# A change to a kernel

A Trainium2 kernel in Tile for eight cores. Each change is traced through the code before it is run; then its result is given, and at the end why.

## The inputs

From the reference program:

~~~python
kernel_name = 'mk_xattn_seq_d2_seqx_r4_da6764'
~~~

The reference program's inputs, by name, type and shape, before any split over the cores:

~~~text
x: bfloat16 [8, 512, 256]
ctx_768: bfloat16 [8, 64, 192]
L0_xattn_ln1_w: bfloat16 [256]
L0_xattn_ln1_b: bfloat16 [256]
L0_xattn_ln2_w: bfloat16 [192]
L0_xattn_ln2_b: bfloat16 [192]
L0_xattn_ln3_w: bfloat16 [256]
L0_xattn_ln3_b: bfloat16 [256]
L0_xattn_Wq: bfloat16 [256, 256]
L0_xattn_Wkv: bfloat16 [192, 512]
L0_xattn_Wproj: bfloat16 [256, 256]
L0_xattn_bproj: bfloat16 [256]
L0_xattn_W1: bfloat16 [256, 1024]
L0_xattn_b1: bfloat16 [1024]
L0_xattn_W2: bfloat16 [1024, 256]
L0_xattn_b2: bfloat16 [256]
L1_xattn_Wq1: bfloat16 [256, 1024]
L1_xattn_Wk1: bfloat16 [256, 1024]
L1_xattn_Wv1: bfloat16 [256, 1024]
L1_xattn_Wo1: bfloat16 [1024, 256]
L1_xattn_bo1: bfloat16 [256]
L1_xattn_Wq2: bfloat16 [256, 1024]
L1_xattn_Wk2: bfloat16 [192, 1024]
L1_xattn_Wv2: bfloat16 [192, 1024]
L1_xattn_Wo2: bfloat16 [1024, 256]
L1_xattn_bo2: bfloat16 [256]
L1_xattn_Wp: bfloat16 [256, 2048]
L1_xattn_bp: bfloat16 [2048]
L1_xattn_Wf: bfloat16 [1024, 256]
L1_xattn_bf: bfloat16 [256]
L1_xattn_g1: bfloat16 [256]
L1_xattn_b1: bfloat16 [256]
L1_xattn_g2: bfloat16 [256]
L1_xattn_b2: bfloat16 [256]
L1_xattn_g3: bfloat16 [256]
L1_xattn_b3: bfloat16 [256]
~~~

## The kernel

This version passes the check below. Parts that the changes do not touch are left out, as marked.

~~~python
from types import SimpleNamespace
from concourse import mybir
from concourse.libnrt import (
    PhysicalAddress,
    get_dma_mask_from_physical,
    logical_to_physical_core_id,
)
from concourse.masks import make_identity
BF = mybir.dt.bfloat16
F32 = mybir.dt.float32
AF = mybir.ActivationFunctionType
ALU = mybir.AluOpType
AX = mybir.AxisListType
CORES = ("core_a", "core_b", "hbm")
# ... lines 15 to 21 stand in the diff
    return {"x": (CORES, None, None), "ctx_768": (CORES, None, None)}
def run(gen):
    for _ in gen:
        pass
def steps(gen, n):
    for _ in range(n):
        if next(gen, "end") == "end":
            return False
    return True
def seq(*gens):
    for g in gens:
        yield from g
def call(f, *a):
    f(*a)
    yield
def weave(a, b, ratio=1.0):
    acc = 0.0
    for _ in a:
        acc += ratio
        n, acc = int(acc), acc - int(acc)
        steps(b, n)
        yield
    yield from b
def kernel(tc, ins, outs):
    nc = tc.nc
    out = outs[0]
    pe, act, dve, pool, sp = nc.tensor, nc.scalar, nc.vector, nc.gpsimd, nc.sync
    with (
        tc.sbuf_pool(name="const", bufs=1) as cp,
        tc.sbuf_pool(name="w", bufs=1) as wp,
        tc.sbuf_pool(name="work", bufs=1) as sb,
        tc.sbuf_pool(name="small", bufs=4) as sm,
        tc.psum_pool(name="psum", bufs=1) as pp,
        tc.manual_schedule(engines={mybir.EngineType.Pool, mybir.EngineType.SP}),
    ):
        def ps(kind, which, shape, dt=F32):
            tag = kind + str(which)
            return pp.tile(shape, dt, name=tag, tag=tag)
        mhalf = cp.tile([128, 4], F32, name="mhalf")
        dve.memset(mhalf[:], -0.5)
        warm = cp.tile([128, 1], F32, name="warm")
        act.activation(warm[:], mhalf[:, 0:1], AF.Exp)
        ident = cp.tile([128, 128], BF, name="ident")
        make_identity(nc, ident[:])
        mask = cp.tile([128, 8], BF, name="mask")
        dve.memset(mask[:], 1.0)
        pool.affine_select(out=mask[:], in_=mask[:], pattern=[[-16, 8]], compare_op=ALU.is_ge, fill=0.0, base=0, channel_multiplier=1)
        pool.affine_select(out=mask[:], in_=mask[:], pattern=[[16, 8]], compare_op=ALU.is_ge, fill=0.0, base=15, channel_multiplier=-1)
        ones = cp.tile([128, 1], BF, name="ones")
        dve.memset(ones[:], 1.0)
        x_in = sb.tile([128, NC, D], BF, name="x_in")
        xv = ins["x"][0, :, :].rearrange("(c p) d -> p c d", p=128)
        ctx = sb.tile([64, 192], BF, name="ctx")
        v2rows = cp.tile([4, 96], BF, name="v2rows")
        vec_groups = (
            (("L0_xattn_ln1_w", 2), ("L0_xattn_ln1_b", 2)),
            (("L0_xattn_ln3_w", 2), ("L0_xattn_ln3_b", 2), ("L0_xattn_b1", 8), ("L1_xattn_g1", 2), ("L1_xattn_b1", 2)),
            (("L1_xattn_g2", 2), ("L1_xattn_b2", 2), ("L1_xattn_g3", 2), ("L1_xattn_b3", 2), ("L1_xattn_bp", 16)),
        )
        vrows, vtile, vcol = [], [], {}
        for gi, group in enumerate(vec_groups):
# ... lines 83 to 89 left out
        def load_vec(name):
            gi, r, k = vcol[name]
            sp.dma_start(out=vrows[gi][r:r + k, :], in_=ins[name][:].rearrange("(r p) -> r p", p=128))
# ... lines 93 to 95 left out
        def load_w(name, p):
# ... lines 97 to 99 left out
            sp.dma_start(out=t[:], in_=src[:, :].rearrange("(k p) m -> p k m", p=p))
            return t
        bias_bc = {}
        def load_bc(name):
            t = cp.tile([128, D], BF, name="bb_" + name)
            sp.dma_start(out=t[:], in_=ins[name][None, :].to_broadcast([128, D]))
            bias_bc[name] = t
        sp.dma_start(out=x_in[:, 0:2], in_=xv[:, 0:2])
        sp.dma_start(out=ctx[:], in_=ins["ctx_768"][0, :, :])
        load_vecs(0)
        sp.dma_start(out=x_in[:, 2:4], in_=xv[:, 2:4])
        sp.dma_start(out=v2rows[0:2, :], in_=ins["L0_xattn_ln2_w"][:].rearrange("(r p) -> r p", p=96))
        sp.dma_start(out=v2rows[2:4, :], in_=ins["L0_xattn_ln2_b"][:].rearrange("(r p) -> r p", p=96))
        Wkv = load_w("L0_xattn_Wkv", 96)
        Wq = load_w("L0_xattn_Wq", 128)
        Wproj = load_w("L0_xattn_Wproj", 128)
        load_bc("L0_xattn_bproj")
        W1 = load_w("L0_xattn_W1", 128)
        load_vecs(1)
        load_bc("L0_xattn_b2")
        W2 = load_w("L0_xattn_W2", 128)
        Wk2 = load_w("L1_xattn_Wk2", 96)
        Wq2 = load_w("L1_xattn_Wq2", 128)
        load_bc("L1_xattn_bo1")
        Wk1 = load_w("L1_xattn_Wk1", 128)
        Wq1 = load_w("L1_xattn_Wq1", 128)
        Wv1 = load_w("L1_xattn_Wv1", 128)
        load_vecs(2)
        Wv2 = load_w("L1_xattn_Wv2", 96)
        Wo1 = load_w("L1_xattn_Wo1", 128)
        load_bc("L1_xattn_bo2")
        Wo2 = load_w("L1_xattn_Wo2", 128)
        load_bc("L1_xattn_bf")
        Wp = load_w("L1_xattn_Wp", 128)
        Wf = load_w("L1_xattn_Wf", 128)
        vbd0 = cp.tile([128, 8, 34], BF, name="vbd0")
        dve.memset(vbd0[:], 0.0)
        dve.memset(vbd0[0:64, :, 16:17], 1.0)
        dve.memset(vbd0[64:128, :, 33:34], 1.0)
        vbd2 = cp.tile([128, 8, 130], BF, name="vbd2")
        dve.memset(vbd2[:], 0.0)
        dve.memset(vbd2[0:64, :, 64:65], 1.0)
        dve.memset(vbd2[64:128, :, 129:130], 1.0)
        kbd2 = sb.tile([128, 8, 128], BF, name="kbd2")
        dve.memset(kbd2[:], 0.0)
        def build_vecs(gi, which):
            n = vrows[gi].shape[0]
            t = ps("m", which, [128, n], BF)
            pe.transpose(t[:], vrows[gi][:], ident[0:n, 0:n])
            dve.tensor_copy(vtile[gi][:], t[:])
        def col(name, i):
            gi, r, _ = vcol[name]
            return vtile[gi][:, r + i:r + i + 1]
        def rows_norm(dst, src, n, npart):
            st = sm.tile([npart, n, 6], F32, name="st", tag="st%d" % npart)
            mv = sm.tile([npart, n, 2], F32, name="mv", tag="mv%d" % npart)
            rs = sm.tile([npart, n], F32, name="rs", tag="rs%d" % npart)
            for c in range(n):
                dve.bn_stats(st[:, c], src(c))
                dve.bn_aggr(mv[:, c], st[:, c])
            dve.tensor_scalar(out=rs[:], in0=mv[:, :, 1], scalar1=EPS, scalar2=None, op0=ALU.add)
# ... lines 161 to 188 stand in the diff
                yield
        def token_tile(name, tag, bufs):
            return sb.tile([128, NC, D], F32, name=name, tag=tag, bufs=bufs)
        def feat_tile(name, n, tag, bufs):
            return sb.tile([128, n, T], BF, name=name, tag=tag, bufs=bufs)
        yT = sb.tile([96, 2, 2, 64], BF, name="yT")
        cT = sb.tile([96, 2, 2, 64], BF, name="cT")
        kbd0 = sb.tile([128, 2, 8, 64], BF, name="kbd0")
        vecs2 = cp.tile([96, 4], F32, name="vecs2")
        def ctx_branch():
            v2ps = ps("o", 1, [96, 4], BF)
            pe.transpose(v2ps[:], v2rows[:], ident[0:4, 0:4])
            dve.tensor_copy(vecs2[:], v2ps[:])
            yn = sb.tile([64, 192], BF, name="yn")
            rows_norm(lambda c: yn[:], lambda c: ctx[:], 1, 64)
            cps = ps("m", 1, [96, 2, 2, 64], BF)
            for k in range(2):
                pe.transpose(cps[:, 0, k], yn[:, k * 96:(k + 1) * 96], ident[0:64, 0:64])
                pe.transpose(cps[:, 1, k], ctx[:, k * 96:(k + 1) * 96], ident[0:64, 0:64])
            yield
            for k in range(2):
                act.activation(yT[:, k], cps[:, 0, k][:, None, :].to_broadcast([96, 2, 64]), AF.Identity, bias=vecs2[:, 2 + k:3 + k], scale=vecs2[:, k:k + 1])
            for r in range(2):
                act.copy(cT[:, :, r], cps[:, 1])
            yield
            kps = ps("s", 1, [128, 2, 64])
            for m in range(2):
                for k in range(2):
                    pe.matmul(kps[:, m], lhsT=Wkv[:, k, m * 128:(m + 1) * 128], rhs=yT[:, k, 0], start=k == 0, stop=k == 1)
            for m in range(2):
                dve.tensor_tensor(
                    out=kbd0[:, m],
                    in0=kps[:, m][:, None, :].to_broadcast([128, 8, 64]),
                    in1=mask[:][:, :, None].to_broadcast([128, 8, 64]),
                    op=ALU.mult,
                )
            yield
            vp0 = ps("o", 1, [128, 8, 2, 16])
            for k in range(2):
                pe.matmul(vp0[:].rearrange("p a b c -> p (a b c)"), lhsT=yT[:, k].rearrange("p a b -> p (a b)"), rhs=Wkv[:, k, 256:512], start=k == 0, stop=k == 1)
            act.copy(vbd0[0:64, :, 0:16], vp0[0:64, :, 0])
            act.copy(vbd0[64:128, :, 17:33], vp0[64:128, :, 1])
            yield
        Mx = cp.tile([128, 2, 8, 128], BF, name="Mx")
        WqT = sb.tile([128, 8, D], BF, name="WqT", tag="P", bufs=3)
        def fold_keys(w):
            kp2 = ps("s", w, [128, 8, 64])
            for m in range(8):
                for k in range(2):
                    pe.matmul(kp2[:, m], lhsT=Wk2[:, k, m * 128:(m + 1) * 128], rhs=cT[:, k, 0], start=k == 0, stop=k == 1)
            act.copy(kbd2[0:64, :, 0:64], kp2[0:64])
            dve.tensor_copy(kbd2[64:128, :, 64:128], kp2[64:128])
        def fold_wq(w, m):
            wt = ps("s", w, [128, 4, D], BF)
            for u in range(4):
                for k in range(2):
                    pe.transpose(wt[:, u, k * 128:(k + 1) * 128], Wq2[:, k, (m + u) * 128:(m + u + 1) * 128], ident[:])
            act.copy(WqT[:, m:m + 2], wt[:, 0:2])
            dve.tensor_copy(WqT[:, m + 2:m + 4], wt[:, 2:4])
        def fold_mx(w, m):
            mp = ps("s", w, [128, 2, 4, 128])
            for k in range(2):
                for u in range(4):
                    pe.matmul(mp[:, k, u], lhsT=WqT[:, m + u, k * 128:(k + 1) * 128], rhs=kbd2[:, m + u], start=True, stop=True)
            act.copy(Mx[:, 0, m:m + 4], mp[:, 0])
            dve.tensor_copy(Mx[:, 1, m:m + 4], mp[:, 1])
        def fold_v(w):
            vp2 = ps("s", w, [128, 2, 4, 2, 64])
            for h in range(2):
                for k in range(2):
                    pe.matmul(vp2[:, h].rearrange("p a b c -> p (a b c)"), lhsT=cT[:, k].rearrange("p a b -> p (a b)"), rhs=Wv2[:, k, h * 512:(h + 1) * 512], start=k == 0, stop=k == 1)
                act.copy(vbd2[0:64, 4 * h:4 * h + 4, 0:64], vp2[0:64, h, :, 0])
                dve.tensor_copy(vbd2[64:128, 4 * h:4 * h + 4, 65:129], vp2[64:128, h, :, 1])
        rden = cp.tile([128, 3, 64], F32, name="rden")
        flag = cp.tile([1, 1], mybir.dt.int32, name="flag")
# ... lines 264 to 270 stand in the diff
            dve.tensor_reduce(out=bad[:], in_=cl[:], op=ALU.max, axis=AX.XY)
            dve.tensor_copy(mybad[:], bad[:].to_broadcast([128, 2]))
        def count_bad():
            fp = ps("m", 0, [1, 16])
            pe.matmul(fp[:], lhsT=ones[:], rhs=allbad[:].rearrange("p r f -> p (r f)"), start=True, stop=True)
            n = sm.tile([1, 1], F32, name="nbad", tag="nbad", bufs=1)
            dve.tensor_reduce(out=n[:], in_=fp[:], op=ALU.add, axis=AX.X)
            dve.tensor_copy(flag[:], n[:])
        def shifted_exp(terms, g, scale, dst):
            s = ps("s", 0, [128, 512])
            w = 512 // len(terms)
            for i, pairs in enumerate(terms):
                for k, (l, r) in enumerate(pairs):
                    pe.matmul(s[:, i * w:(i + 1) * w], lhsT=l, rhs=r, start=k == 0, stop=k == len(pairs) - 1)
# ... lines 285 to 293 stand in the diff
                pe.transpose(tp[:, b], pb[:, b * 128:(b + 1) * 128], ident[:])
            if len(dst.shape) == 4:
                dve.tensor_copy(dst, tp[:].rearrange("p (a b) q -> p a b q", b=2))
# ... lines 297 to 309 stand in the diff
            xTa = feat_tile("xTa", 2, "xT", 3)
# ... lines 311 to 342 stand in the diff
                    dve.reciprocal(r, o[:, :, 16])
                    on = sm.tile([128, 16, 16], BF, name="on0", tag="on0")
                    dve.tensor_tensor(out=on[:], in0=o[:, :, 0:16], in1=r[:, :, None].to_broadcast([128, 16, 16]), op=ALU.mult)
# ... lines 346 to 372 stand in the diff
            oT = feat_tile("oT", 8, "oT", 2)
            v1 = sb.tile([128, NC, 16, 65], BF, name="v1", tag="v1")
# ... lines 375 to 388 stand in the diff
                    pe.matmul(v[:].rearrange("p a b -> p (a b)"), lhsT=xTc[:, k, c * 128:(c + 1) * 128], rhs=Wv1[:, k, g * 512:(g + 1) * 512], start=k == 0, stop=k == 1)
                if eng is act:
                    act.copy(v1[:, c, 8 * g:8 * g + 8, 0:64], v[:])
# ... lines 392 to 427 stand in the diff
                    P = scores(m, h)
                    yield
                    for e in extra.get(m, ()):
                        e()
                        yield
                    if prev is not None:
                        pv(m - 1, h, prev)
                        yield
                    prev = P
# ... lines 437 to 443 stand in the diff
            def ln_g2(h):
# ... lines 445 to 517 stand in the diff
        ov = out[:, :, :].rearrange("r (c p) d -> p c r d", p=128)
        every = sb.tile([128, NC, 8, D], BF, name="every")
        def again():
# ... lines 521 to 543 stand in the diff
                    cc.remote_dma_broadcast_einops(every[:, c], yo[:, c], remote_sem=cc.sems[c], repeat="R p f -> S p R f")
                for c in range(NC):
                    cc.wait_inc(cc.sems[c], 16, acquire=[every[:, c]])
            for c in range(NC):
                sp.dma_start(out=ov[:, c], in_=every[:, c])
        f = stages(False)
# ... lines 550 to 557 stand in the diff
        steps(B, 1)
        steps(ctxg, 1)
        steps(A, 1)
        run(ctxg)
        steps(A, 2)
        steps(B, 2)
        build_vecs(1, 1)
        steps(A, 2)
        steps(B, 2)
        steps(A, 2)
        fold_keys(0)
        steps(A, 1)
        steps(B, 2)
        fold_wq(0, 0)
        steps(A, 1)
        steps(A, 1)
        steps(B, 2)
        steps(A, 1)
        steps(B, 1)
        steps(A, 2)
        fold_wq(1, 4)
        steps(B, 1)
        steps(A, 1)
        steps(B, 2)
        steps(A, 1)
# ... lines 583 to 590 stand in the diff
            for g in range(2):
                f.proj_v(c, g, "mo"[g], 0, (act, dve)[g])
        steps(B, 1)
        fold_mx(0, 0)
        fold_mx(1, 4)
        fold_v(0)
# ... lines 597 to 617 stand in the diff
                me = arm.pa.phys
                dst = logical_to_physical_core_id(arm.logical - rank, arm.node_id_4, trn_type="TRN2")
                pa = PhysicalAddress.from_phys(dst)
                mask = get_dma_mask_from_physical(me, dst)
                cc.remote_dma(every[:, c, rank], yo[:, c], remote_sem=cc.sems[c], pid=pa.pnc, routing_id=arm.pa.rid, dma_engine_mask=mask)
# ... lines 623 to 647 stand in the diff
~~~

## The check

Each version is built for the chip and then run in the instruction-level simulator with its race detector on. The run must end, and the outputs must be finite and agree with the reference within bounds. A version can fail by a data race, a semaphore race, a deadlock, NaN or inf, wrong values, a read of memory that it has not written, or a refusal by the build. The simulator fills memory that was never written with NaN and refuses most reads of bytes that still belong to an earlier tile. Tile gives a tile its slot at its first write; tiles of one tag take their slots in the order in which the code first writes them, while other ready work may be reordered; a deadlock over slots is found when the kernel is built.

## Change 1, to the kernel above

~~~diff
--- before.py
+++ after.py
@@ -15,7 +15,6 @@
 GROUP = [list(range(8))]
 EPS = 1e-5
 T = 512
-H = 256
 NC = 4
 D = 256
 def input_shard_spec():
@@ -161,28 +160,30 @@
             pool.tensor_tensor(out=rs[:], in0=rs[:], in1=mhalf[0:npart, 0:n], op=ALU.pow)
             for c in range(n):
                 dve.tensor_scalar(out=dst(c), in0=src(c), scalar1=mv[:, c, 0:1], scalar2=rs[:, c:c + 1], op0=ALU.subtract, op1=ALU.mult)
-        def toks(h):
-            return slice(h * H, (h + 1) * H)
+        class Group:
+            def __init__(self, c0, n, w):
+                self.c0, self.n, self.w, self.W = c0, n, w, n * 128
+                self.chunks = range(c0, c0 + n)
+                self.toks = slice(c0 * 128, (c0 + n) * 128)
         def layernorm_T(x, xT, h, gname, bname, after=None):
-            xn = sm.tile([128, 2, D], BF, name="xn", tag="xn", bufs=2)
-            rows_norm(lambda c: xn[:, c], lambda c: x[:, 2 * h + c], 2, 128)
+            xn = sm.tile([128, h.n, D], BF, name="xn", tag="xn", bufs=3)
+            rows_norm(lambda c: xn[:, c], lambda c: x[:, h.c0 + c], h.n, 128)
             if after is not None:
                 after()
             yield
-            tp = ps("m", h, [128, 2, H], BF)
-            for c in range(2):
+            tp = ps("m", h.w, [128, 2, h.W], BF)
+            for c in range(h.n):
                 for k in range(2):
                     pe.transpose(tp[:, k, c * 128:(c + 1) * 128], xn[:, c, k * 128:(k + 1) * 128], ident[:])
-            act.activation(xT[:, 0, toks(h)], tp[:, 0], AF.Identity, bias=col(bname, 0), scale=col(gname, 0))
-            dve.tensor_scalar(out=xT[:, 1, toks(h)], in0=tp[:, 1], scalar1=col(gname, 1), scalar2=col(bname, 1), op0=ALU.mult, op1=ALU.add)
+            act.activation(xT[:, 0, h.toks], tp[:, 0], AF.Identity, bias=col(bname, 0), scale=col(gname, 0))
+            dve.tensor_scalar(out=xT[:, 1, h.toks], in0=tp[:, 1], scalar1=col(gname, 1), scalar2=col(bname, 1), op0=ALU.mult, op1=ALU.add)
             yield
         def residual(res, x, h, bias):
-            for c in (2 * h, 2 * h + 1):
+            for c in h.chunks:
                 pool.tensor_tensor(out=res[:, c], in0=x[:, c], in1=bias_bc[bias][:], op=ALU.add)
         def out_proj(xo, lhsT, W, nk, res, h):
-            for u in range(2):
-                c = 2 * h + u
-                y = ps("om"[u], h, [128, D])
+            for c in h.chunks:
+                y = ps("om"[(c - h.c0) % 2], h.w, [128, D])
                 for k in range(nk):
                     pe.matmul(y[:], lhsT=lhsT[:, k, c * 128:(c + 1) * 128], rhs=W[:, k, :], start=k == 0, stop=k == nk - 1)
                 dve.tensor_tensor(out=xo[:, c], in0=y[:], in1=res[:, c], op=ALU.add)
@@ -264,7 +265,7 @@
         mybad = cp.tile([128, 2], BF, name="mybad")
         allbad = cp.tile([128, 8, 2], BF, name="allbad")
         def check_range():
-            cl = sm.tile([128, 3, 64], F32, name="cl", tag="cl", bufs=1)
+            cl = sm.tile([128, 3, 64], F32, name="cl", tag="xn", bufs=3)
             bad = sm.tile([128, 1], F32, name="bad", tag="bad", bufs=1)
             dve.tensor_scalar(out=cl[:], in0=rden[:], scalar1=1e-20, scalar2=1e20, op0=ALU.max, op1=ALU.min)
             dve.tensor_tensor(out=cl[:], in0=cl[:], in1=rden[:], op=ALU.not_equal)
@@ -285,9 +286,9 @@
             sv = s[:].rearrange("p (g k) -> p g k", g=g)
             mx = sm.tile([128, g], F32, name="mx", tag="mx", bufs=1)
             dve.tensor_reduce(out=mx[:], in_=sv, op=ALU.max, axis=AX.X)
-            sd = sm.tile([128, 512], F32, name="sd", tag="sd", bufs=1)
+            sd = sm.tile([128, 512], F32, name="sd", tag="gs", bufs=2)
             dve.tensor_tensor(out=sd[:].rearrange("p (g k) -> p g k", g=g), in0=sv, in1=mx[:][:, :, None].to_broadcast([128, g, 512 // g]), op=ALU.subtract)
-            pb = sm.tile([128, 512], BF, name="pb", tag="pb", bufs=1)
+            pb = sm.tile([128, 512], BF, name="pb", tag="xn", bufs=3)
             act.activation(pb[:], sd[:], AF.Exp, scale=scale)
             tp = ps("s", 1, [128, 4, 128], BF)
             for b in range(4):
@@ -297,13 +298,19 @@
             else:
                 dve.tensor_copy(dst, tp[:])
         last = {}
+        GA, GB = Group(0, 2, 0), Group(2, 2, 1)
+        G1, G2 = Group(2, 1, 1), Group(3, 1, 0)
         def stages(safe):
             def inv(i, o, n):
                 if safe:
                     return sm.tile([128, n], F32, name="rs%d" % i, tag="rs%d" % i)[:]
                 return rden[:, i, o:o + n]
+            def inv1(h, m):
+                if safe:
+                    return sm.tile([128, h.n, 2], F32, name="rs1", tag="rs1")[:]
+                return rden[:, 1].rearrange("p (c m u) -> p c m u", c=NC, m=8)[:, h.c0:h.c0 + h.n, m]
             x1 = token_tile("x1", "xo", 2)
-            res0 = token_tile("res0", "res", 2)
+            res0 = token_tile("res0", "res", 3)
             qT0 = feat_tile("qT0", 2, "oT0", 2)
             P0 = feat_tile("P0", 8, "Px", 1)
             oT0 = feat_tile("oT0", 2, "oT0", 2)
@@ -311,32 +318,31 @@
             def ln1(h):
                 yield from layernorm_T(x_in, xTa, h, "L0_xattn_ln1_w", "L0_xattn_ln1_b")
             def l0_attn(h):
-                q = ps("m", h, [128, 2, H])
+                q = ps("m", h.w, [128, 2, h.W])
                 for m in range(2):
                     for k in range(2):
-                        pe.matmul(q[:, m], lhsT=Wq[:, k, m * 128:(m + 1) * 128], rhs=xTa[:, k, toks(h)], start=k == 0, stop=k == 1)
-                dve.tensor_copy(qT0[:, 0, toks(h)], q[:, 0])
-                act.copy(qT0[:, 1, toks(h)], q[:, 1])
+                        pe.matmul(q[:, m], lhsT=Wq[:, k, m * 128:(m + 1) * 128], rhs=xTa[:, k, h.toks], start=k == 0, stop=k == 1)
+                dve.tensor_copy(qT0[:, 0, h.toks], q[:, 0])
+                act.copy(qT0[:, 1, h.toks], q[:, 1])
                 residual(res0, x_in, h, "L0_xattn_bproj")
                 yield
                 if safe:
-                    for c in (2 * h, 2 * h + 1):
+                    for c in h.chunks:
                         cs = slice(c * 128, c * 128 + 128)
                         for m in range(2):
                             shifted_exp([[(qT0[:, m, cs], kbd0[:, m].rearrange("p a b -> p (a b)"))]], 8, 0.25, P0[:, 4 * m:4 * m + 4, cs])
                 for j in range(0, 0 if safe else 8, 4):
-                    s = ps("s", h, [128, 4, H])
+                    s = ps("s", h.w, [128, 4, h.W])
                     for u in range(4):
                         m, o = (j + u) // 4, ((j + u) % 4) * 2
-                        pe.matmul(s[:, u], lhsT=kbd0[:, m, o:o + 2].rearrange("p a b -> p (a b)"), rhs=qT0[:, m, toks(h)], start=True, stop=True)
-                    act.activation(P0[:, j:j + 4, toks(h)], s[:], AF.Exp, scale=0.25)
-                    if h and j:
+                        pe.matmul(s[:, u], lhsT=kbd0[:, m, o:o + 2].rearrange("p a b -> p (a b)"), rhs=qT0[:, m, h.toks], start=True, stop=True)
+                    act.activation(P0[:, j:j + 4, h.toks], s[:], AF.Exp, scale=0.25)
+                    if h is GB and j:
                         act.activation(warm[:], P0[:, 7, T - 1:T], AF.Gelu)
                     yield
-                otp = ps("m", h, [128, 2, H], BF)
-                for u in range(2):
-                    c = 2 * h + u
-                    o = ps("o", h, [128, 16, 17])
+                otp = ps("m", h.w, [128, 2, h.W], BF)
+                for u, c in enumerate(h.chunks):
+                    o = ps("o", h.w, [128, 16, 17])
                     for j in range(8):
                         pe.matmul(o[:, 2 * j:2 * j + 2].rearrange("p a b -> p (a b)"), lhsT=P0[:, j, c * 128:(c + 1) * 128], rhs=vbd0[:, j], start=True, stop=True)
                     r = inv(0, c * 16, 16)
@@ -346,27 +352,27 @@
                     for k in range(2):
                         pe.transpose(otp[:, k, u * 128:(u + 1) * 128], on[:, 8 * k:8 * k + 8].rearrange("p a b -> p (a b)"), ident[:])
                     yield
-                act.copy(oT0[:, 0, toks(h)], otp[:, 0])
-                dve.tensor_copy(oT0[:, 1, toks(h)], otp[:, 1])
+                act.copy(oT0[:, 0, h.toks], otp[:, 0])
+                dve.tensor_copy(oT0[:, 1, h.toks], otp[:, 1])
                 yield from out_proj(x1, oT0, Wproj, 2, res0, h)
             x2 = token_tile("x2", "xo", 2)
-            res1 = token_tile("res1", "res", 2)
+            res1 = token_tile("res1", "res", 3)
             xTb = feat_tile("xTb", 2, "xT", 3)
             hT = feat_tile("hT", 8, "hT", 1)
             def ln3(h):
                 yield from layernorm_T(x1, xTb, h, "L0_xattn_ln3_w", "L0_xattn_ln3_b", lambda: residual(res1, x1, h, "L0_xattn_b2"))
             def l0_ffn(h):
-                hp = ps("s", h, [128, 4, H])
+                hp = ps("s", h.w, [128, 4, h.W])
                 for m in range(0, 8, 4):
                     for u in range(4):
                         for k in range(2):
-                            pe.matmul(hp[:, u], lhsT=W1[:, k, (m + u) * 128:(m + u + 1) * 128], rhs=xTb[:, k, toks(h)], start=k == 0, stop=k == 1)
+                            pe.matmul(hp[:, u], lhsT=W1[:, k, (m + u) * 128:(m + u + 1) * 128], rhs=xTb[:, k, h.toks], start=k == 0, stop=k == 1)
                     for u in range(4):
-                        act.activation(hT[:, m + u, toks(h)], hp[:, u], AF.Gelu, bias=col("L0_xattn_b1", m + u))
+                        act.activation(hT[:, m + u, h.toks], hp[:, u], AF.Gelu, bias=col("L0_xattn_b1", m + u))
                     yield
                 yield from out_proj(x2, hT, W2, 8, res1, h)
             x3 = token_tile("x3", "xo", 2)
-            res2 = token_tile("res2", "res", 2)
+            res2 = token_tile("res2", "res", 3)
             xTc = feat_tile("xTc", 2, "xT", 3)
             qT = feat_tile("qT", 8, "qT", 2)
             kT = feat_tile("kT", 8, "qT", 2)
@@ -375,14 +381,14 @@
             def ln_g1(h):
                 yield from layernorm_T(x2, xTc, h, "L1_xattn_g1", "L1_xattn_b1", lambda: residual(res2, x2, h, "L1_xattn_bo1"))
             def proj_pair(dst, W, m, h, kind, w, eng):
-                q = ps(kind, w, [128, 2, H])
+                q = ps(kind, w, [128, 2, h.W])
                 for u in range(2):
                     for k in range(2):
-                        pe.matmul(q[:, u], lhsT=W[:, k, (m + u) * 128:(m + u + 1) * 128], rhs=xTc[:, k, toks(h)], start=k == 0, stop=k == 1)
+                        pe.matmul(q[:, u], lhsT=W[:, k, (m + u) * 128:(m + u + 1) * 128], rhs=xTc[:, k, h.toks], start=k == 0, stop=k == 1)
                 if eng is act:
-                    act.copy(dst[:, m:m + 2, toks(h)], q[:])
+                    act.copy(dst[:, m:m + 2, h.toks], q[:])
                 else:
-                    dve.tensor_copy(dst[:, m:m + 2, toks(h)], q[:])
+                    dve.tensor_copy(dst[:, m:m + 2, h.toks], q[:])
             def proj_v(c, g, kind, w, eng):
                 v = ps(kind, w, [128, 8, 64])
                 for k in range(2):
@@ -392,36 +398,38 @@
                 else:
                     dve.tensor_copy(v1[:, c, 8 * g:8 * g + 8, 0:64], v[:])
             def scores(m, h):
-                P = sb.tile([128, 2, 2, 2, H], BF, name="P", tag="P", bufs=3)
+                P = sb.tile([128, 2, 4, h.W], BF, name="P", tag="P", bufs=3)
                 if safe:
-                    for c in range(2):
-                        qs = slice((2 * h + c) * 128, (2 * h + c + 1) * 128)
+                    for c in h.chunks:
+                        cs = slice((c - h.c0) * 128, (c - h.c0 + 1) * 128)
                         for u in range(2):
                             r = slice(64 * u, 64 * u + 64)
-                            shifted_exp([[(qT[r, m, qs], kT[r, m, :])]], 1, 0.125, P[:, :, u, :, c * 128:(c + 1) * 128])
-                for kk in range(0 if safe else 2):
-                    s = ps("s", kk, [128, 2, 2, H])
-                    for kc in range(2):
+                            shifted_exp([[(qT[r, m, c * 128:c * 128 + 128], kT[r, m, :])]], 1, 0.125, P[:, u, :, cs])
+                    return P
+                nk = 512 // h.W
+                for kk in range(4 // nk):
+                    s = ps("s", kk if h.n == 2 else m % 2, [128, 2, nk, h.W])
+                    for kc in range(nk):
                         for u in range(2):
                             r = slice(64 * u, 64 * u + 64)
-                            kcol = (2 * kk + kc) * 128
-                            pe.matmul(s[:, u, kc], lhsT=kT[r, m, kcol:kcol + 128], rhs=qT[r, m, toks(h)], start=True, stop=True)
-                    last["exp"] = act.activation(P[:, kk], s[:], AF.Exp, scale=0.125)
+                            kcol = (nk * kk + kc) * 128
+                            pe.matmul(s[:, u, kc], lhsT=kT[r, m, kcol:kcol + 128], rhs=qT[r, m, h.toks], start=True, stop=True)
+                    last["exp"] = act.activation(P[:, :, nk * kk:nk * kk + nk], s[:], AF.Exp, scale=0.125)
                 return P
             def pv(m, h, P):
-                on = sm.tile([128, 2, 2, 64], BF, name="on1", tag="on1", bufs=2)
-                o = ps("o", h, [128, 2, 2, 65])
-                for c in range(2):
+                on = sm.tile([128, h.n, 2, 64], BF, name="on1", tag="on1", bufs=2)
+                o = ps("o", h.w, [128, h.n, 2, 65])
+                for c in range(h.n):
                     for u in range(2):
                         for kc in range(4):
-                            pe.matmul(o[:, c, u], lhsT=P[:, kc // 2, u, kc % 2, c * 128:(c + 1) * 128], rhs=v1[:, kc, 2 * m + u], start=kc == 0, stop=kc == 3)
-                r = inv(1, (h * 8 + m) * 4, 4).rearrange("p (a b) -> p a b", b=2)
+                            pe.matmul(o[:, c, u], lhsT=P[:, u, kc, c * 128:(c + 1) * 128], rhs=v1[:, kc, 2 * m + u], start=kc == 0, stop=kc == 3)
+                r = inv1(h, m)
                 dve.reciprocal(r, o[:, :, :, 64])
-                dve.tensor_tensor(out=on[:], in0=o[:, :, :, 0:64], in1=r[:, :, :, None].to_broadcast([128, 2, 2, 64]), op=ALU.mult)
-                tp = ps("m", h, [128, H], BF)
-                for c in range(2):
+                dve.tensor_tensor(out=on[:], in0=o[:, :, :, 0:64], in1=r[:, :, :, None].to_broadcast([128, h.n, 2, 64]), op=ALU.mult)
+                tp = ps("m", h.w, [128, h.W], BF)
+                for c in range(h.n):
                     pe.transpose(tp[:, c * 128:(c + 1) * 128], on[:, c].rearrange("p a b -> p (a b)"), ident[:])
-                dve.tensor_copy(oT[:, m, toks(h)], tp[:])
+                dve.tensor_copy(oT[:, m, h.toks], tp[:])
             def self_attn(h, extra):
                 prev = None
                 for m in range(8):
@@ -437,7 +445,7 @@
                 pv(7, h, prev)
                 yield
             x4 = token_tile("x4", "xo", 2)
-            res3 = token_tile("res3", "res", 2)
+            res3 = token_tile("res3", "res", 3)
             xTd = feat_tile("xTd", 2, "xT", 3)
             P2 = feat_tile("P2", 8, "Px", 1)
             oT2 = feat_tile("oT2", 8, "oT", 2)
@@ -445,73 +453,74 @@
                 yield from layernorm_T(x3, xTd, h, "L1_xattn_g2", "L1_xattn_b2", lambda: residual(res3, x3, h, "L1_xattn_bo2"))
             def cross_attn(h):
                 if safe:
-                    for c in (2 * h, 2 * h + 1):
+                    for c in h.chunks:
                         cs = slice(c * 128, c * 128 + 128)
                         for m in range(0, 8, 4):
                             shifted_exp([[(xTd[:, k, cs], Mx[:, k, m + u]) for k in range(2)] for u in range(4)], 8, 0.125, P2[:, m:m + 4, cs])
-                for m in range(0, 0 if safe else 8, 4):
-                    s = ps("s", h, [128, 4, H])
-                    for u in range(4):
+                nm = 1024 // h.W
+                for m in range(0, 0 if safe else 8, nm):
+                    s = ps("s", h.w, [128, nm, h.W])
+                    for u in range(nm):
                         for k in range(2):
-                            pe.matmul(s[:, u], lhsT=Mx[:, k, m + u], rhs=xTd[:, k, toks(h)], start=k == 0, stop=k == 1)
-                    act.activation(P2[:, m:m + 4, toks(h)], s[:], AF.Exp, scale=0.125)
+                            pe.matmul(s[:, u], lhsT=Mx[:, k, m + u], rhs=xTd[:, k, h.toks], start=k == 0, stop=k == 1)
+                    act.activation(P2[:, m:m + nm, h.toks], s[:], AF.Exp, scale=0.125)
                     yield
-                for u in range(2):
-                    c = 2 * h + u
+                for c in h.chunks:
                     on = sm.tile([128, 16, 64], BF, name="on2", tag="on2", bufs=2)
-                    if h and not safe:
-                        o = ps("s", u, [128, 16, 64])
-                        d = ps("o", u, [128, 16])
+                    wide = h is G2 and not safe
+                    if wide:
+                        o = ps("s", 1, [128, 16, 64])
+                        d = ps("o", h.w, [128, 16])
                         for j in range(8):
-                            pe.matmul(o[:, 2 * j:2 * j + 2].rearrange("p a b -> p (a b)"), lhsT=P2[:, j, c * 128:(c + 1) * 128], rhs=vbd2[:, j].rearrange("p (a b) -> p a b", b=65)[:, :, 0:64], start=True, stop=True)
-                            pe.matmul(d[:, 2 * j:2 * j + 2], lhsT=P2[:, j, c * 128:(c + 1) * 128], rhs=vbd2[:, j].rearrange("p (a b) -> p a b", b=65)[:, :, 64], start=True, stop=True)
+                            v = vbd2[:, j].rearrange("p (a b) -> p a b", b=65)
+                            pe.matmul(o[:, 2 * j:2 * j + 2].rearrange("p a b -> p (a b)"), lhsT=P2[:, j, c * 128:(c + 1) * 128], rhs=v[:, :, 0:64], start=True, stop=True)
+                            pe.matmul(d[:, 2 * j:2 * j + 2], lhsT=P2[:, j, c * 128:(c + 1) * 128], rhs=v[:, :, 64], start=True, stop=True)
                         r = inv(2, c * 16, 16)
                         dve.reciprocal(r, d[:])
                         for j0 in (0, 8):
                             dve.tensor_tensor(out=on[:, j0:j0 + 8], in0=o[:, j0:j0 + 8], in1=r[:, j0:j0 + 8][:, :, None].to_broadcast([128, 8, 64]), op=ALU.mult)
                         yield
-                    for j0, n in () if h and not safe else ((0, 3), (3, 3), (6, 2)):
-                        o = ps("o", h, [128, 6, 65])
+                    for j0, n in () if wide else ((0, 3), (3, 3), (6, 2)):
+                        o = ps("o", h.w, [128, 6, 65])
                         for j in range(n):
                             pe.matmul(o[:, 2 * j:2 * j + 2].rearrange("p a b -> p (a b)"), lhsT=P2[:, j0 + j, c * 128:(c + 1) * 128], rhs=vbd2[:, j0 + j], start=True, stop=True)
                         r = inv(2, c * 16 + 2 * j0, 2 * n)
                         dve.reciprocal(r, o[:, 0:2 * n, 64])
                         dve.tensor_tensor(out=on[:, 2 * j0:2 * j0 + 2 * n], in0=o[:, 0:2 * n, 0:64], in1=r[:, :, None].to_broadcast([128, 2 * n, 64]), op=ALU.mult)
                         yield
-                    tp = ps("m", h, [128, 8, 128], BF)
+                    tp = ps("m", h.w, [128, 8, 128], BF)
                     for k in range(8):
                         pe.transpose(tp[:, k], on[:, 2 * k:2 * k + 2].rearrange("p a b -> p (a b)"), ident[:])
-                    if h:
-                        act.copy(oT2[:, 0:4, c * 128:(c + 1) * 128], tp[:, 0:4])
-                        dve.tensor_copy(oT2[:, 4:8, c * 128:(c + 1) * 128], tp[:, 4:8])
+                    if wide:
+                        dve.tensor_copy(oT2[:, 0:4, c * 128:(c + 1) * 128], tp[:, 0:4])
+                        act.copy(oT2[:, 4:8, c * 128:(c + 1) * 128], tp[:, 4:8])
                     else:
                         act.copy(oT2[:, :, c * 128:(c + 1) * 128], tp[:])
                     yield
                 yield from out_proj(x4, oT2, Wo2, 8, res3, h)
-            res4 = token_tile("res4", "res", 2)
+            res4 = token_tile("res4", "res", 3)
             xTe = feat_tile("xTe", 2, "xT", 3)
             hT2 = feat_tile("hT2", 8, "hT", 1)
             def ln_g3(h):
                 yield from layernorm_T(x4, xTe, h, "L1_xattn_g3", "L1_xattn_b3", lambda: residual(res4, x4, h, "L1_xattn_bf"))
             def geglu(h):
-                g = ps("s", h, [128, 4, H])
-                for m in range(0, 8, 4):
-                    gs = sm.tile([128, 4, H], BF, name="gs", tag="gs", bufs=2)
-                    for u in range(4):
+                nm, na = 1024 // h.W, 512 // h.W
+                g = ps("s", h.w, [128, nm, h.W])
+                for m in range(0, 8, nm):
+                    gs = sm.tile([128, nm, h.W], BF, name="gs", tag="gs", bufs=2)
+                    for u in range(nm):
                         for k in range(2):
-                            pe.matmul(g[:, u], lhsT=Wp[:, k, 1024 + (m + u) * 128:1024 + (m + u + 1) * 128], rhs=xTe[:, k, toks(h)], start=k == 0, stop=k == 1)
-                    for u in range(4):
+                            pe.matmul(g[:, u], lhsT=Wp[:, k, 1024 + (m + u) * 128:1024 + (m + u + 1) * 128], rhs=xTe[:, k, h.toks], start=k == 0, stop=k == 1)
+                    for u in range(nm):
                         act.activation(gs[:, u], g[:, u], AF.Gelu, bias=col("L1_xattn_bp", 8 + m + u))
                     yield
-                    for v in range(0, 4, 2):
-                        a = ps("mo"[v // 2], h, [128, 2, H])
-                        for w in range(2):
-                            u = v + w
+                    for v in range(0, nm, na):
+                        a = ps("mo"[v // na % 2], h.w, [128, na, h.W])
+                        for w in range(na):
                             for k in range(2):
-                                pe.matmul(a[:, w], lhsT=Wp[:, k, (m + u) * 128:(m + u + 1) * 128], rhs=xTe[:, k, toks(h)], start=k == 0, stop=k == 1)
-                        for w in range(2):
-                            u = v + w
-                            dve.scalar_tensor_tensor(out=hT2[:, m + u, toks(h)], in0=a[:, w], scalar=col("L1_xattn_bp", m + u), in1=gs[:, u], op0=ALU.add, op1=ALU.mult)
+                                pe.matmul(a[:, w], lhsT=Wp[:, k, (m + v + w) * 128:(m + v + w + 1) * 128], rhs=xTe[:, k, h.toks], start=k == 0, stop=k == 1)
+                        for w in range(na):
+                            dve.scalar_tensor_tensor(out=hT2[:, m + v + w, h.toks], in0=a[:, w], scalar=col("L1_xattn_bp", m + v + w), in1=gs[:, v + w], op0=ALU.add, op1=ALU.mult)
                         yield
             return SimpleNamespace(**locals())
         yo = sb.tile([128, NC, D], BF, name="yo")
@@ -521,23 +530,23 @@
             g = stages(True)
             dve.memset(g.v1[:, :, :, 64:65], 1.0)
             for stage in (g.ln1, g.l0_attn, g.ln3, g.l0_ffn, g.ln_g1):
-                for h in range(2):
+                for h in (GA, GB):
                     run(stage(h))
-            for h in range(2):
+            for h in (GA, GB):
                 for m in range(0, 8, 2):
                     g.proj_pair(g.kT, Wk1, m, h, "m", 0, dve)
                     g.proj_pair(g.qT, Wq1, m, h, "m", 1, dve)
             for c in range(NC):
                 for v in range(2):
                     g.proj_v(c, v, "m", v, dve)
-            for h in range(2):
+            for h in (GA, GB):
                 run(g.self_attn(h, {}))
-            for h in range(2):
+            for h in (GA, GB):
                 run(out_proj(g.x3, g.oT, Wo1, 8, g.res2, h))
             for stage in (g.ln_g2, g.cross_attn, g.ln_g3, g.geglu):
-                for h in range(2):
+                for h in (GA, GB):
                     run(stage(h))
-            for h in range(2):
+            for h in (GA, GB):
                 run(out_proj(yo, g.hT2, Wf, 8, g.res4, h))
             with tc.collective(replica_groups=GROUP, shared_outs=[every[:]], sems=NC) as cc:
                 for c in range(NC):
@@ -550,8 +559,8 @@
         dve.memset(f.v1[:, :, :, 64:65], 1.0)
         build_vecs(0, 0)
         ctxg = ctx_branch()
-        A = seq(f.ln1(0), f.l0_attn(0), f.ln3(0), f.l0_ffn(0), f.ln_g1(0))
-        B = seq(f.ln1(1), f.l0_attn(1), f.ln3(1), f.l0_ffn(1), f.ln_g1(1))
+        A = seq(f.ln1(GA), f.l0_attn(GA), f.ln3(GA), f.l0_ffn(GA), f.ln_g1(GA))
+        B = seq(f.ln1(GB), f.l0_attn(GB), f.ln3(GB), f.l0_ffn(GB), f.ln_g1(GB))
         steps(A, 1)
         steps(ctxg, 1)
         steps(A, 1)
@@ -583,8 +592,8 @@
         build_vecs(2, 0)
         steps(B, 2)
         for i, m in enumerate(range(0, 8, 2)):
-            f.proj_pair(f.kT, Wk1, m, 0, "mo"[i % 2], 0, act)
-            f.proj_pair(f.qT, Wq1, m, 0, "om"[i % 2], 0, dve)
+            f.proj_pair(f.kT, Wk1, m, GA, "mo"[i % 2], 0, act)
+            f.proj_pair(f.qT, Wq1, m, GA, "om"[i % 2], 0, dve)
             if i == 0:
                 steps(B, 1)
         for c in range(2):
@@ -597,21 +606,30 @@
         run(A)
         run(B)
         pool.memset(every[:], 0.0)
-        f.proj_pair(f.kT, Wk1, 0, 1, "m", 1, act)
+        f.proj_pair(f.kT, Wk1, 0, GB, "m", 1, act)
         for c in (2, 3):
             f.proj_v(c, 0, "o", 1, dve)
         extraA = {
-            0: [lambda: f.proj_pair(f.kT, Wk1, 2, 1, "m", 1, dve)],
-            1: [lambda: f.proj_pair(f.qT, Wq1, 0, 1, "o", 1, dve)],
-            2: [lambda: f.proj_pair(f.kT, Wk1, 4, 1, "m", 1, dve)],
+            0: [lambda: f.proj_pair(f.kT, Wk1, 2, GB, "m", 1, dve)],
+            1: [lambda: f.proj_pair(f.qT, Wq1, 0, GB, "o", 1, dve)],
+            2: [lambda: f.proj_pair(f.kT, Wk1, 4, GB, "m", 1, dve)],
             3: [lambda c=c: f.proj_v(c, 1, "om"[c % 2], 1, dve) for c in (2, 3)],
-            4: [lambda: f.proj_pair(f.kT, Wk1, 6, 1, "m", 1, dve)],
-            5: [lambda: f.proj_pair(f.qT, Wq1, 2, 1, "o", 1, dve)],
-            6: [lambda: f.proj_pair(f.qT, Wq1, 4, 1, "m", 1, dve)],
-            7: [lambda: f.proj_pair(f.qT, Wq1, 6, 1, "o", 1, dve)],
+            4: [lambda: f.proj_pair(f.kT, Wk1, 6, GB, "m", 1, dve)],
+            5: [lambda: f.proj_pair(f.qT, Wq1, 2, GB, "o", 1, dve)],
+            6: [lambda: f.proj_pair(f.qT, Wq1, 4, GB, "m", 1, dve)],
+            7: [lambda: f.proj_pair(f.qT, Wq1, 6, GB, "o", 1, dve)],
         }
-        run(f.self_attn(0, extraA))
-        run(weave(f.self_attn(1, {}), seq(out_proj(f.x3, f.oT, Wo1, 8, f.res2, 0), f.ln_g2(0), f.cross_attn(0), f.ln_g3(0)), 1.2))
+        def post(h):
+            yield from out_proj(f.x3, f.oT, Wo1, 8, f.res2, h)
+            yield from f.ln_g2(h)
+            yield from f.cross_attn(h)
+            yield from f.ln_g3(h)
+        def final(h):
+            yield from f.geglu(h)
+            yield from out_proj(yo, f.hT2, Wf, 8, f.res4, h)
+        run(f.self_attn(GA, extraA))
+        run(weave(f.self_attn(G1, {}), post(GA), 1.0))
+        run(weave(f.self_attn(G2, {}), post(G1), 0.8))
         def send(cc, c):
             for arm in tc.SwitchCoreId([mybir.EngineType.Pool], n=512):
                 rank = arm.logical % 8
@@ -623,25 +641,25 @@
                 if rank == 0:
                     cc.wait_inc(cc.sems[c], 4 * 16 + 4 * 8, acquire=[every[:, c]])
         with tc.collective(replica_groups=GROUP, shared_outs=[every[:], allbad[:]], sems=NC + 1) as cc:
-            run(out_proj(f.x3, f.oT, Wo1, 8, f.res2, 1))
-            run(f.ln_g2(1))
             with tc.issue_after(last["exp"].ins):
-                run(f.geglu(0))
-            run(f.cross_attn(1))
+                p2 = post(G2)
+                steps(p2, 3)
+                run(f.geglu(GA))
+                run(p2)
             check_range()
-            run(f.ln_g3(1))
             cc.remote_dma_broadcast_einops(allbad[:], mybad[:], remote_sem=cc.sems[NC], repeat="R p f -> S p R f")
-            run(out_proj(yo, f.hT2, Wf, 8, f.res4, 0))
+            run(out_proj(yo, f.hT2, Wf, 8, f.res4, GA))
             for c in (0, 1):
                 send(cc, c)
                 sp.dma_start(out=ov[:, c], in_=every[:, c])
-            run(f.geglu(1))
-            run(out_proj(yo, f.hT2, Wf, 8, f.res4, 1))
+            run(final(G1))
+            send(cc, 2)
+            sp.dma_start(out=ov[:, 2], in_=every[:, 2])
+            run(final(G2))
             cc.wait_inc(cc.sems[NC], 16, acquire=[allbad[:]])
             count_bad()
-            for c in (2, 3):
-                send(cc, c)
-                sp.dma_start(out=ov[:, c], in_=every[:, c])
+            send(cc, 3)
+            sp.dma_start(out=ov[:, 3], in_=every[:, 3])
         bad = nc.values_load(flag[:], min_val=0, max_val=2048)
         with tc.If(bad > 0):
             again()
~~~

### Trace

1. Hunks in order.
- `H` and `toks` go; `Group` carries `c0`, `n`, `w` (PSUM suffix), `W` and `toks`.
- `layernorm_T`, `residual` and `out_proj` take a group; tag `xn` goes from 2 to 3 slots.
- `cl` and `pb` move to tag `xn`, `sd` moves to tag `gs`.
- `res` goes from 2 to 3 slots; `inv1` re-indexes `rden[:, 1]`.
- `scores` and `pv`: P becomes `[128, 2, 4, h.W]`; the score bank is `s0`/`s1` by `m % 2` for single-chunk groups.
- `cross_attn` and `geglu`: `nm` and `na` depend on `h.W`; the `wide` branch applies only to G2.
- `again` uses GA and GB; the schedule becomes GA, then G1 beside post(GA), then G2 beside post(G1).
- In the collective, chunk 2 is sent before final(G2).

2. Names. Is `toks(` or `H` still used? Every printed use is replaced. The left-out lines 83 to 99 sit in the vector and weight loaders, whose printed parts use neither. GA to G2 are bound before `stages` is called, and generator bodies run later.

3. PSUM sizes. The six tags are m0, m1, o0, o1 (one bank each) and s0, s1 (two each), eight banks in all. For W=128 the scores tile is 2·4·128·4 = 4096 B; the cross tile `[128, 8, 128]` is 4096; the geglu `g` is 4096 and `a` is `[128, 4, 128]`, 2048. The wide `o` is 16·64·4 = 4096 and `d` is 64 B. No tag grows, and no 128-column slice straddles a bank.

4. Row tiles in `scores`. `kT[r, ...]` with r = 0:64 and 64:128 gives two row tiles, and the Trainium skill's PSUM page says different row tiles may not write one bank at once. Does the new layout mix them? `s[:, u]` starts at u·nk·W·4. For W=256, nk=2 this is u·2048; for W=128, nk=4 it is also u·2048. Each row tile owns its bank, so no collision follows.

5. P layout. GA: kk=0 writes `P[:, :, 0:2]`, kk=1 writes `P[:, :, 2:4]`. G1: `4 // nk` = 1 and one activation writes `P[:, :, 0:4]`. `pv` reads `P[:, u, kc, c*128:...]`, with key chunk nk·kk+kc matching `kcol`. The safe path writes `P[:, u, :, cs]`, three dims, taken by `dve.tensor_copy(dst, tp[:])`; query columns are local through `c - h.c0`. P is 2·4·256·2 = 4096 B, equal to WqT in that tag.

6. `rden` coverage. In `inv1`, 64 columns split as c=4, m=8, u=2. GA fills c 0 and 1, G1 fills 2, G2 fills 3, for every m. Row 0 is filled by GA and GB at `c * 16`. Row 2: chunks 0 to 2 take pieces at 0, 6 and 12 of widths 6, 6 and 4; chunk 3 takes 16 at once in the wide branch. `check_range` stands after `run(p2)`, so all 192 columns precede its first read in code and Tile orders the dependence.

7. Slots of `res`. res0, res1, res2 fill three slots. res3 is first written in post(GA)'s ln_g2 and takes res0's slot, last read in l0_attn of A or B, both finished. res4 is first written by ln_g3(GA), before res2's last read in post(G2)'s out_proj; it takes res1's slot, free after l0_ffn of both. With three slots there is no cycle. The safe stage's res0 takes res2's slot, finished by then.

8. Other rotating SBUF tags. xo: x3 takes x1's slot, x4 takes x2's; x2's last readers are in ln_g1, before `run(A)` and `run(B)` end. xT: xTd takes xTa's, xTe takes xTb's. P2 takes P0's slot, hT2 takes hT's. oT and oT2 have one each. Each predecessor's last reader precedes in code. xn is held across one yield per generator, so at most two with A and B; `cl` is opened when none is paused. In the safe path sd and pb finish within a call.

9. PSUM tiles held across yields under weave. Weave 1: self_attn(G1) uses s0/s1, o1, m1; post(GA) uses s0, o0, m0. The shared s0: `scores` fills and exponentiates before its yield, and `cross_attn` does the same per m. Weave 2: self_attn(G2) uses s0/s1, o0, m0; post(G1) uses s1, o1, m1, again one step per tile. `geglu` holds `g` on s0 over yields for GA, but is run whole, while p2 is paused after ln_g2. `out_proj`'s `yield` is inside its chunk loop, so three steps are one for chunk 3 plus two for the layernorm. No second tile of a tag opens while an earlier one still has readers to come.

10. Data for G1 and G2. Their qT columns come from the GB projections `qT ... 0, 2, 4, 6` in extraA, kT and v1 likewise, all inside `run(f.self_attn(GA, extraA))`. In weave 1, m=0 for G1 therefore reads complete kT and v1. post(G1) reads oT chunk 2 after weave 1 ends; post(G2) reads chunk 3 after weave 2.

11. geglu arithmetic. GA: m = 0, 4; v = 0, 2, with `"mo"[0]` and `"mo"[1]`. G1: m = 0 only; v = 0, 4, again m then o. Gate biases are `8 + m + u` up to 15, inside the 16 of bp. hT2 rows are m+v+w, 0 to 7. The k loop closes before the next `a` slice starts, so clearing the bank's bits harms no open group. The same holds for `pv`'s kc loop. In the wide branch every matmul is a single complete group.

12. Pool and SP order, which is manual. Pool now runs chunk 0, 1 and 2 sends, then the wait on `sems[NC]`, then chunk 3. Can rank 0 stall the others? Its wait on `sems[2]` needs the peers' chunk 2, which they send without awaiting any chunk from rank 0. The `allbad` broadcast precedes every send, so rank 0 has issued it before blocking. final(G2) has no Pool compute. Each `sems[c]` still gets one send per rank. yo chunk 2 is read while chunk 3 is written, and `every` chunks are likewise disjoint. Neither a hang nor an unordered access follows.

13. `issue_after` now covers more ACT work of p2. The edges point back to the last exp of G2, already traced, so no cycle.

14. SBUF space. Growth is 4096 (res) + 1024 (xn) − 768 − 2048 − 1024 = 1280 B. A rough sum with inferred weight shapes is: weights 57344; work pool 126848 (res 12288, P 12288, qT 16384, oT 16384, every 16384 and the rest); const near 11712; small near 15840. That is about 211744 against about 208 KiB, about 1.1 KiB spare. The vrows and vtile shapes stand in left-out lines, so the margin is not exact, but the sum fits.

15. Weighing. No slot cycle, bank clash or index gap remains. The riskiest new access is the score write with two row tiles into a reshaped `s`, closed by `[128, 2, nk, h.W]` keeping u on a whole bank; next is res4, closed by `"res", 3`. The thin SBUF margin is the residual risk. The forecast is that the version passes.

Verdict before the run: it passes the check (chance of passing: 85 in 100).

### Result

The version passed the check.

## Why change 1 passed

A near version deadlocked:

~~~text
concourse.bass_interp.DeadlockException: Deadlock detected!
Tile res4_236 (needed by I-1469, InstTensorTensor from kernel.py::183) is waiting for a slot of tag 'res' of pool 'work' (bufs=2); all of that tag's slots are held by res2_225, res3_232.
Tile s0_1691 (needed by I-1692, InstMatmult from kernel.py::416) is waiting for a slot of tag 's0' (without tag= or offset=, a tile's tag is its name) of pool 'psum' (bufs=1); all of that tag's slots are held by s0_1618.
If the tiles on a line above must be live at the same time, raise bufs= for their tag or give some of them another tag.
[cut]
~~~

From that version to this one (the hunks that bear on the fault; 2 others are left out):

~~~diff
--- before.py
+++ after.py
@@ -311,5 +311,5 @@
                 return rden[:, 1].rearrange("p (c m u) -> p c m u", c=NC, m=8)[:, h.c0:h.c0 + h.n, m]
             x1 = token_tile("x1", "xo", 2)
-            res0 = token_tile("res0", "res", 2)
+            res0 = token_tile("res0", "res", 3)
             qT0 = feat_tile("qT0", 2, "oT0", 2)
             P0 = feat_tile("P0", 8, "Px", 1)
@@ -357,5 +357,5 @@
                 yield from out_proj(x1, oT0, Wproj, 2, res0, h)
             x2 = token_tile("x2", "xo", 2)
-            res1 = token_tile("res1", "res", 2)
+            res1 = token_tile("res1", "res", 3)
             xTb = feat_tile("xTb", 2, "xT", 3)
             hT = feat_tile("hT", 8, "hT", 1)
@@ -373,5 +373,5 @@
                 yield from out_proj(x2, hT, W2, 8, res1, h)
             x3 = token_tile("x3", "xo", 2)
-            res2 = token_tile("res2", "res", 2)
+            res2 = token_tile("res2", "res", 3)
             xTc = feat_tile("xTc", 2, "xT", 3)
             qT = feat_tile("qT", 8, "qT", 2)
@@ -446,5 +446,5 @@
                 yield
             x4 = token_tile("x4", "xo", 2)
-            res3 = token_tile("res3", "res", 2)
+            res3 = token_tile("res3", "res", 3)
             xTd = feat_tile("xTd", 2, "xT", 3)
             P2 = feat_tile("P2", 8, "Px", 1)
@@ -499,5 +499,5 @@
                     yield
                 yield from out_proj(x4, oT2, Wo2, 8, res3, h)
-            res4 = token_tile("res4", "res", 2)
+            res4 = token_tile("res4", "res", 3)
             xTe = feat_tile("xTe", 2, "xT", 3)
             hT2 = feat_tile("hT2", 8, "hT", 1)
~~~

The riskiest place is tag `res`. `ln_g3(GA)` sits in `post(GA)`, which runs beside `self_attn(G1)`, so `residual(res4, x4, h, "L1_xattn_bf")` first writes res4 there. At that point res2 is still needed for chunks 2 and 3, by `post(G1)` and `post(G2)` through `out_proj(f.x3, f.oT, Wo1, 8, f.res2, h)`. Likewise res3 is still needed by the later chunks' `out_proj(x4, oT2, Wo2, 8, res3, h)`. Three residual tiles are therefore live at once.

With `"res", 3`, res4 takes the slot of res1, whose last read was in `l0_ffn`, before `run(A)` and `run(B)` end.

The near version had `"res", 2`. Its message names exactly this: res4_236 waits on tag 'res' with bufs=2, "held by res2_225, res3_232". The message's second line, an `InstMatmult` waiting for s0_1691 behind s0_1618, is likely part of the same stall; the first holder's stage is not printed. The deciding rule comes from the message and the stated slot behaviour: a tag needs as many slots as it has tiles that must be live at the same time, or the build finds a deadlock. No program came of the near version, so nothing reached a chip.

The trace in hindsight. The forecast was right. Step 7 decided it: it named res4's write "before res2's last read in post(G2)'s out_proj" and the free slot of res1.

Step 10 is false in "kT and v1 likewise, all inside `run(f.self_attn(GA, extraA))`": `f.proj_pair(f.kT, Wk1, 0, GB, "m", 1, act)` and `f.proj_v(c, 0, "o", 1, dve)` stand before that run; the data is still ready.

Step 12 is false in "then the wait on `sems[NC]`" and "before blocking": `cc.wait_inc` by default only declares a count and holds no engine; the later access to `allbad` or `every` waits.

Step 14's sum uses inferred shapes; the pass settles that the build finds room.

To carry over. When a schedule is split into finer groups so that a later stage of one group runs before an earlier stage of another, count the tiles of each shared tag live between first write and last read, and compare with `bufs`.
